# A change to a kernel

A Trainium2 kernel in raw Bass for eight cores. Each change is traced through the code before it is run; then its result is given, and at the end why.

## The inputs

From the reference program:

~~~python
kernel_name = 'mk_conv_preact_d2_conv_nchw2048_r2_bb03f7'
~~~

The reference program's inputs, by name, type and shape, before any split over the cores:

~~~text
x: float32 [4, 1024, 32, 32]
L0_conv_w_hw: float32 [32, 32, 1, 1]
L0_conv_b_hw: float32 [32]
L0_conv_gn_w: float32 [32]
L0_conv_gn_b: float32 [32]
L0_conv_w_b1: float32 [32, 32, 3, 3]
L0_conv_b_b1: float32 [32]
L0_conv_a_b1: float32 [1]
L0_conv_w_b2: float32 [32, 32, 3, 3]
L0_conv_b_b2: float32 [32]
L0_conv_a_b2: float32 [1]
L0_conv_w_cat: float32 [32, 64, 1, 1]
L0_conv_b_cat: float32 [32]
L1_conv_w_hw: float32 [32, 32, 1, 1]
L1_conv_b_hw: float32 [32]
L1_conv_gn_w: float32 [32]
L1_conv_gn_b: float32 [32]
L1_conv_w_b1: float32 [32, 32, 3, 3]
L1_conv_b_b1: float32 [32]
L1_conv_a_b1: float32 [1]
L1_conv_w_b2: float32 [32, 32, 3, 3]
L1_conv_b_b2: float32 [32]
L1_conv_a_b2: float32 [1]
L1_conv_w_cat: float32 [32, 64, 1, 1]
L1_conv_b_cat: float32 [32]
~~~

## The kernel

This version passes the check below. Parts that the changes do not touch are left out, as marked.

~~~python
from contextlib import ExitStack
import numpy as np
import concourse.bass as bass
from concourse import mybir
from concourse.alu_op_type import AluOpType as ALU
ACT = mybir.ActivationFunctionType
F32 = mybir.dt.float32
F16 = mybir.dt.float16
BF16 = mybir.dt.bfloat16
I32 = mybir.dt.int32
AX = mybir.AxisListType
CORES = 8
P = 128
B, CH, H, W = 4, 1024, 32, 32
CG = 32
G = P // CG
NPIX = H * W
TILES = B * CH // P // CORES
EPS = 1e-5
LAYERS = 2
LAST = LAYERS * TILES - 1
GX = 256
SHIFTS = (-1, 0, 1, 3)
PITCH = W + 2
LEAD = 2
SLOTS = H + 1
PADDED = LEAD + SLOTS * PITCH + 2
CONV_BASE = (0, -1)
CONV_DX = ((-1, 0, 1), (-2, 0, 2))
CONV_BLOCKS = ((0, 1, 2, None), (0, None, 1, 2))
HALF = NPIX // 2
HROWS = H // 2
VEC = ("b_hw", "gn_w", "gn_b", "b_b1", "b_b2", "b_cat", "a_b1", "a_b2")
NV = len(VEC)
C_CONV = NV
N_SMALL = C_CONV + 2 * 3 * CG
C_CATN = 0
C_CATT = 2 * P
N_CAT = 4 * P
REPS = 3
HLS = 3
class Inst:
    def __init__(self, n):
        self.n = n
    def __add__(self, d):
        return Inst(self.n + d)
    def __sub__(self, d):
        return Inst(self.n - d)
    @property
    def live(self):
        return 0 <= self.n <= LAST
    @property
    def layer(self):
        return self.n // TILES
    @property
    def parity(self):
        return self.n % 2
    @property
    def tile(self):
        return self.n % TILES
    @property
    def before(self):
        return Inst(self.n - TILES)
    @property
    def after(self):
        return Inst(self.n + TILES)
    def done(self, per=1):
        return (self.n + 1) * per
    @property
    def whole(self):
        return [(self.n + 1, slice(0, NPIX))]
    @property
    def parts(self):
        if self.n < LAST:
            return self.whole
        return [(self.n + 1 + i, slice(i * HALF, (i + 1) * HALF)) for i in range(2)]
def half(stage, i):
    def on_half(n):
        stage(n, n.parts[i:i + 1])
    return on_half
def run_steps(prologue, order, epilogue):
    ahead = set()
    for stage, n in prologue:
        stage(Inst(n))
        ahead.add((stage, n))
    for n in range(LAST):
        for stage, offset in order:
            if Inst(n + offset).live and (stage, n + offset) not in ahead:
                stage(Inst(n + offset))
    for stage, offset in epilogue:
        stage(Inst(LAST + offset))
def build(nc, x_in, par_in, hw_in, cat_in, out):
    with ExitStack() as ctx:
        def sb(name, shape, dt=F32):
            return ctx.enter_context(nc.sbuf_tensor(name, shape, dt))
        def psum(name, shape):
            return ctx.enter_context(nc.psum_tensor(name, shape, F32))
        sems = {}
        def sem(name):
            if name not in sems:
                sems[name] = ctx.enter_context(nc.semaphore(name))
            return sems[name]
# ... lines 103 to 108 left out
        single = {name: sb(name, [P, LAYERS])
                  for name in ("negbmax", "e11", "e11sum", "x11", "k0", "half_b_hw", "gn_w_n", "gn_w_v", "v12",
                               "least_v", "size_v", "small_v", "v_base", "vs_base", "vs_base_r", "whole_v",
                               "per_share", "half_tanh")}
        def col(name, la, k=None):
            return single[name][:, la:la + 1] if k is None else pair[name][:, la, k:k + 1]
        wscaled = sb("wscaled", [P, LAYERS, 2, 3 * CG])
# ... lines 116 to 122 left out
        nums = sb("nums", [P, 5])
# ... lines 124 to 153 left out
        SM = {}
        def sm(name, n, width=1):
            if name not in SM:
                SM[name] = (sum(w for _, w in SM.values()), width)
            at, w = SM[name]
            assert at + w <= 48
            return small[:, n.n % 4, at:at + w]
# ... lines 161 to 165 left out
        hps = psum("hps", [P, 512])
        LARGEST, LARGEST_CAT, SHARES = slice(0, 2 * LAYERS), slice(4, 4 + LAYERS), slice(8, 8 + 2 * LAYERS)
        HW_OUT = slice(0, 2 * H)
        MEAN, VAR, LOGIT, KAPPA = slice(0, 1), slice(4, 5), slice(8, 9), slice(12, 13)
        MOMENTS = slice(VAR.start, VAR.start + 2)
        def weights_bank(n):
            return zps[0] if n.n == LAST else wps
        def sum_of(n):
            return pre[0] if n.n == LAST else wsum
        def share_bank(n):
            return sps if n.n == LAST else hps
        def img(ap):
            return ap.rearrange("p (h w) -> p h w", w=W)
        def need(eng, name, n, per=1):
            if n.live:
                eng.wait_ge(sem(name), n.done(per))
        def sum_x(n):
            return sm("mom", n, 2)[:, 0:1]
        def sum_sq(n):
            return sm("mom", n, 2)[:, 1:2]
        def need_sums(eng, n):
            if n.layer == 0:
                need(eng, "sx", n)
            else:
                need(eng, "xnew", n.before)
        COPIES = [(g, s) for s in range(len(SHIFTS)) for g in range(G)]
        FIRST_BLOCKS = G * (len(SHIFTS) - 1)
        def need_first_blocks(eng, n):
            eng.wait_ge(sem(f"rep{n.n % REPS}"), 16 * (n.n // REPS + 1) * FIRST_BLOCKS)
        def need_last_block(eng, n):
            eng.wait_ge(sem(f"rep_last{n.n % REPS}"), 16 * (n.n // REPS + 1) * G)
        def x_of(n):
            return xin[n.tile] if n.layer == 0 else xmid[n.tile]
        FIRST_HALVES = [(f"load0_{i}", slice(i * HALF, (i + 1) * HALF)) for i in range(2)]
        def need_x(eng, n):
            if n.layer == 0:
                for name in (s for s, _ in FIRST_HALVES) if n.n == 0 else (f"load{n.tile}",):
                    eng.wait_ge(sem(name), 16)
            else:
                need(eng, "xnew", n.before)
        def replicate(eng, n):
            need(eng, "l", n)
            need(eng, "z2", n - REPS)
            eng.wait_ge(sem("pads"), HLS + 2 * REPS)
            src, dst = hl[n.n % HLS], rep[n.n % REPS]
            for g, s in COPIES:
                shift = SHIFTS[s]
                r0 = max(0, shift - 1)
                r1 = min(H, H + shift)
                at = LEAD + (r0 - shift + 1) * PITCH
                size = (r1 - r0) * PITCH
                eng.dma_start(
                    dst[s * CG:(s + 1) * CG, g, :, at:at + size],
                    src[g * CG:(g + 1) * CG, :, r0 * PITCH:r0 * PITCH + size],
                ).then_inc(sem(f"rep_last{n.n % REPS}" if s == len(SHIFTS) - 1 else f"rep{n.n % REPS}"), 16)
        block = ctx.enter_context(nc.Block())
        @block.sync
        def _(sp):
            for half_sem, at in FIRST_HALVES:
                sp.dma_start(xin[0][:, at], x_in[0][:, at]).then_inc(sem(half_sem), 16)
            sp.dma_start(par[:], par_in).then_inc(sem("par"), 16)
            def load(n):
                sp.dma_start(xin[n.tile][:], x_in[n.tile]).then_inc(sem(f"load{n.tile}"), 16)
            def load_hw(n):
                sp.dma_start(w_hw[:], hw_in).then_inc(sem("w_hw"), 16)
            def load_cat(n):
                sp.dma_start(w_cat[:], cat_in).then_inc(sem("w_cat"), 16)
            def replicate_all(n):
                replicate(sp, n)
            def store(n):
                if n.layer == 1:
                    for i, (count, at) in enumerate(n.parts):
                        if n.n == LAST - 1:
                            sp.wait_ge(sem("fin_pool"), 1)
                        else:
                            sp.wait_ge(sem("fin"), count - TILES - (n.n == LAST))
                        sp.dma_start(out[n.tile][:, at], yout[n.tile][:, at]).then_inc(sem(f"store{n.tile}_{i}"), 16)
            run_steps([(load, 1), (load_hw, 0), (load, 2), (load_cat, 0), (load, 3), (replicate_all, 0), (replicate_all, 1)],
                      [(replicate_all, 2), (store, -2)],
                      [(store, -2), (store, -1), (store, 0)])
            for n in range(TILES, LAST + 1):
                for i, _ in enumerate(Inst(n).parts):
                    sp.wait_ge(sem(f"store{n % TILES}_{i}"), 16)
        @block.gpsimd
        def _(pool):
            g = nc.gpsimd
            chain = [0]
            def then(ins):
                chain[0] += 1
                ins.then_inc(sem("setup_pool"), 1)
                pool.wait_ge(sem("setup_pool"), chain[0])
            then(g.memset(ones_blk[:], 0.0))
            for i in range(G):
                at = slice(i * CG, (i + 1) * CG)
                g.memset(ones_blk[at, at], 1.0).then_inc(sem("blocks"), 1)
            pool.wait_ge(sem("blocks"), G)
            g.memset(ones_all[:], 1.0).then_inc(sem("ones_all"), 1)
            g.memset(nums[:, 0:1], -0.5)
            g.memset(nums[:, 1:2], 0.5)
            g.memset(nums[:, 2:3], -1.0 / NPIX)
            g.memset(nums[:, 3:4], (4 * GX) ** 2 * EPS * NPIX)
            then(g.memset(nums[:, 4:5], 0.5 / GX))
            for i in range(HLS):
                rows = hl[i][:].rearrange("p e (h w) -> p (e h) w", w=PITCH)
                g.memset(rows[:, :, W:PITCH], 0.0).then_inc(sem("pads"), 1)
            head = LEAD + (1 - min(SHIFTS)) * PITCH
            tail = LEAD + (SLOTS + 1 - max(SHIFTS) - 1) * PITCH
            for i in range(REPS):
                g.memset(rep[i][:, :, :, 0:head], 0.0).then_inc(sem("pads"), 1)
                g.memset(rep[i][:, :, :, tail:PADDED], 0.0).then_inc(sem("pads"), 1)
            def deviation(n):
                need(pool, "veps", n)
                g.tensor_tensor(sm("rs", n, 2), sm("veps", n, 2), nums[:, 0:2], ALU.pow).then_inc(sem("rs"), 1)
                need(pool, "rs", n)
                g.tensor_tensor(sm("nmr", n), sm("negm", n), sm("rs", n, 2)[:, 0:1], ALU.mult).then_inc(sem("nmr"), 1)
            def normalise(n):
                need(pool, "xnew", n - 4)
                need(pool, "wsum", n - 3)
                g.tensor_scalar(gx[n.n % 4][:], x_of(n)[:], sm("negm", n), sm("rs", n, 2)[:, 0:1],
                                ALU.add, ALU.mult).then_inc(sem("gx"), 1)
            def half_scale(n):
                g.tensor_tensor(sm("hr", n), sm("rs", n, 2)[:, 0:1], nums[:, 4:5], ALU.mult).then_inc(sem("hr"), 1)
            def low(n):
                need(pool, "gx", n)
                need(pool, "h", n)
                dst = hl[n.n % HLS][:, :, :].rearrange("p e (h w) -> p e h w", w=PITCH)
                g.tensor_tensor(dst[:, 1, :, 0:W], img(gx[n.n % 4][:]), dst[:, 0, :, 0:W],
                                ALU.subtract).then_inc(sem("l"), 1)
            def scale_blocks(n):
                pool.wait_ge(sem("bases"), 1)
                for la in range(LAYERS):
                    g.tensor_scalar(v12_blk[:, la], ones_blk[:], col("v12", la), 0.0, ALU.mult, ALU.add).then_inc(sem("v12_blk"), 1)
                    g.tensor_scalar(v12_hi[:, la], ones_blk[:], col("v12", la), 0.0, ALU.mult, ALU.add).then_inc(sem("v12_blk"), 1)
            def scale_bases(n):
                for la in range(LAYERS):
                    g.tensor_scalar(v_blk[:, la], ones_blk[:], col("v_base", la), 0.0, ALU.mult, ALU.add).then_inc(sem("v_blk"), 1)
            def gate_columns(n):
                need(pool, "thw", n)
                g.tensor_scalar(colp1[n.n % 4][:], thw[n.n % 4][:, H:2 * H], 1.0, 1.0, ALU.add,
                                ALU.mult).then_inc(sem("colp1"), 1)
                need(pool, "colp1", n)
                need(pool, "gate", n - 2)
                need(pool, "gx", n)
                need(pool, "pre_c", n - 2)
                cols = colp1[n.n % 4][:].unsqueeze(1).broadcast_to([P, H, W])
                g.tensor_tensor(img(gate1[n.parity][:]), img(gx[n.n % 4][:]), cols, ALU.mult).then_inc(sem("gate1"), 1)
            def gate_mean(n):
                need(pool, "gate", n)
                g.tensor_tensor(sm("negmu", n), sm("gsum", n), nums[:, 2:3], ALU.mult).then_inc(sem("negmu"), 1)
            def gate_rstd(n):
                need(pool, "sqg", n)
                g.tensor_tensor(sm("vg", n), sm("gsq", n), nums[:, 3:4], ALU.add).then_inc(sem("vg"), 1)
                need(pool, "vg", n)
                g.tensor_tensor(sm("rg", n), sm("vg", n), nums[:, 0:1], ALU.pow).then_inc(sem("rg"), 1)
                need(pool, "rg", n)
                if n.n == 0:
# ... lines 322 to 328 left out
            def totals(n):
                g.tensor_scalar(sm("cx", n), sm("negm", n), float(NPIX), sum_x(n),
                                ALU.mult, ALU.add).then_inc(sem("cx"), 1)
                need(pool, "cx", n)
                g.tensor_tensor(sm("gsumx", n), sm("cx", n), sm("rs", n, 2)[:, 0:1], ALU.mult).then_inc(sem("gsumx"), 1)
                if n.layer == 0:
                    g.tensor_scalar(keep[:, n.tile:n.tile + 1], sm("negm", n), -2.0 * GX, 0.0,
# ... lines 336 to 344 left out
                if n.n == 0:
                    pool.wait_ge(sem("weights"), 1)
                scales = pair["scale"][:, n.layer]
                g.tensor_tensor(sm("gs", n, 2), scales, sm("gsumx", n).broadcast_to([P, 2]), ALU.mult).then_inc(sem("gs"), 1)
            def final(n):
                pool.wait_ge(sem("mty"), n.tile + 1)
                need(pool, "xnew", n)
                y = yout[n.tile]
                g.tensor_scalar(y[:], y[:], 0.5 / GX, mt[:, n.tile:n.tile + 1], ALU.mult, ALU.add).then_inc(sem("fin_pool"), 1)
            run_steps([(deviation, 0), (normalise, 0), (half_scale, 0), (deviation, 1), (normalise, 1), (low, 1),
                       (half_scale, 1), (deviation, 2), (half_scale, 2), (normalise, 2), (low, 2), (gate_columns, 0),
# ... lines 356 to 360 left out
        def _(act):
# ... lines 362 to 364 left out
            for blk, value in ((mean_blk, group_mean), (var_blk, group_mean / GX ** 2), (half_blk, 0.5)):
                a.activation(blk[:], ones_blk[:], ACT.Identity, scale=value).then_inc(sem("scaled_blocks"), 1)
            def softmax_gn_b(n):
                act.wait_ge(sem("negbmax"), 1)
                for la in range(LAYERS):
                    a.activation(col("e11", la), vec["gn_b"][la], ACT.Exp, bias=col("negbmax", la)).then_inc(sem("e11"), 1)
                    a.activation(gnb_e[:, la], gnb_all[:, la], ACT.Exp, bias=col("negbmax", la),
                                 accum_out=col("e11sum", la)).then_inc(sem("e11"), 1)
            def scale_cat(n):
                act.wait_ge(sem("w_cat"), 16)
                act.wait_ge(sem("weights"), 1)
                for la in range(LAYERS):
                    for k in range(2):
                        at = C_CATT + k * P
                        a.activation(cat_t[:, la, k], w_cat[:, la, at:at + P], ACT.Identity,
                                     scale=col("unscale", la, k)).then_inc(sem("cat_t"), 1)
            def square_x(n):
                need_x(act, n)
                need(act, "sqx", n - 1)
# ... lines 384 to 391 left out
                a.activation(junk[0][:], x_of(n)[:], ACT.Square, bias=sm("negm", n),
                             accum_out=sum_sq(n)).then_inc(sem("sqx"), 1)
            def high(n):
                need(act, "nmr", n)
                if (n - HLS).live:
                    need_first_blocks(act, n - HLS)
                    need_last_block(act, n - HLS)
                need(act, "wgx", n - HLS)
                dst = hl[n.n % HLS][:, :, :].rearrange("p e (h w) -> p e h w", w=PITCH)
                a.activation(dst[:, 0, :, 0:W], img(x_of(n)[:]), ACT.Identity, bias=sm("nmr", n),
                             scale=sm("rs", n, 2)[:, 0:1]).then_inc(sem("h"), 1)
            def gate_input(n):
                need(act, "negm", n)
                need(act, "rows", n)
                need(act, "xs", n)
                need(act, "hw", n - 4)
                a.activation(hwin[n.n % 4][:], xs[n.n % 4][:], ACT.Identity, bias=sm("negm", n),
                             scale=1.0 / W).then_inc(sem("hwin"), 1)
            def gates(n):
                need(act, "hw", n)
                need(act, "hr", n)
                if n.n == 0:
                    act.wait_ge(sem("scaled_vec"), 1)
                a.activation(thw[n.n % 4][:], sps[:, HW_OUT], ACT.Tanh, bias=col("half_b_hw", n.layer),
                             scale=sm("hr", n)).then_inc(sem("thw"), 1)
            def square_gate(n):
                need(act, "negmu", n)
                need(act, "sqg", n - 1)
                a.activation(junk[1][:], gate[n.parity][:], ACT.Square, bias=sm("negmu", n),
                             accum_out=sm("gsq", n)).then_inc(sem("sqg"), 1)
            def slope_conv(n, k, parts):
                need(act, f"pre{k + 1}", n - 1)
                la = n.layer
                for count, at in parts:
                    act.wait_ge(sem(f"z{k + 1}"), count)
                    a.activation(slope[k][:, at], zps[k][:, at], ACT.Identity, bias=col("slope_b", la, k),
                                 scale=vec[f"a_b{k + 1}"][la]).then_inc(sem(f"slope{k + 1}"), 1)
            def slope1(n):
                slope_conv(n, 0, n.whole)
            def slope2(n, parts=None):
                slope_conv(n, 1, parts or n.parts)
            def exponent(n):
                need(act, "negmax", n)
                a.activation(sm("e", n), lrep[n.n % 4][:, 0:1], ACT.Exp, bias=sm("negmax", n)).then_inc(sem("exp"), 1)
                a.activation(eall[n.n % 4][:], lall[n.n % 4][:], ACT.Exp, bias=sm("negmax", n),
                             accum_out=sm("esum", n)).then_inc(sem("esum"), 1)
            def constant_terms(n):
                need(act, "rsum", n)
                a.activation(sm("x21", n), sm("e", n), ACT.Identity, scale=sm("rsum", n)).then_inc(sem("x21"), 1)
                need(act, "shift", n)
                need(act, "x21", n)
                a.activation(sm("c", n), sm("x21", n), ACT.Identity, bias=col("k0", n.layer),
                             scale=sm("shift", n)).then_inc(sem("c"), 1)
            def kappa(n):
                need(act, "kappa", n)
                a.activation(sm("kap", n), share_bank(n)[:, KAPPA], ACT.Identity).then_inc(sem("kap"), 1)
            def tanh_weights(n, parts=None):
                need(act, "kap", n)
                for count, at in parts or n.parts:
                    act.wait_ge(sem("w"), count)
                    w = weights_bank(n)[:, at]
                    a.activation(w, w, ACT.Tanh, bias=sm("kap", n),
                                 scale=col("half_tanh", n.layer)).then_inc(sem("tanhw"), 1)
            def final(n, parts=None):
                if n.layer == 1:
                    act.wait_ge(sem("mty"), n.tile + 1)
                    y = yout[n.tile]
                    for count, at in parts or n.parts:
                        act.wait_ge(sem("xnew"), count)
                        a.activation(y[:, at], y[:, at], ACT.Identity, bias=mt[:, n.tile:n.tile + 1], scale=0.5 / GX).then_inc(sem("fin"), 1)
            run_steps([(square_x, 0), (high, 0), (square_x, 1), (high, 1), (square_x, 2), (gate_input, 0), (gates, 0),
                       (softmax_gn_b, 0), (high, 2), (scale_cat, 0), (gate_input, 1), (gates, 1), (gate_input, 2),
                       (square_x, 3), (slope1, 0), (slope2, 0), (square_gate, 0)],
                      [(slope2, -1), (gates, 1), (square_gate, 0), (square_x, 2), (exponent, -1),
                       (slope1, 0), (constant_terms, -1), (final, -2), (high, 2), (kappa, -1), (tanh_weights, -1),
                       (gate_input, 2)],
                      [(slope2, -1), (square_gate, 0), (exponent, -1), (slope1, 0), (constant_terms, -1), (final, -2),
                       (half(slope2, 0), 0), (half(slope2, 1), 0), (exponent, 0), (constant_terms, 0),
                       (kappa, -1), (tanh_weights, -1), (kappa, 0), (half(tanh_weights, 0), 0),
                       (half(tanh_weights, 1), 0), (half(final, 0), 0), (half(final, 1), 0)])
        @block.vector
        def _(dve):
            v = nc.vector
            chain = [0]
            def then(ins):
                chain[0] += 1
                ins.then_inc(sem("setup_dve"), 1)
                dve.wait_ge(sem("setup_dve"), chain[0])
# ... lines 480 to 482 left out
            def vec_of(name):
                return par[:, :, VEC.index(name)]
            def largest_conv(la):
                def stage(n):
                    dve.wait_ge(sem("par"), 16)
                    for k in range(2):
                        at = C_CONV + k * 3 * CG
                        v.tensor_reduce(wmax[:, 2 * la + k:2 * la + k + 1], par[:, la, at:at + 3 * CG], AX.X, ALU.max,
                                        apply_absolute_value=True).then_inc(sem("wmax"), 1)
                return stage
            def largest_cat(n):
                dve.wait_ge(sem("w_cat"), 16)
                for la in range(LAYERS):
                    v.tensor_reduce(wmax[:, 2 * LAYERS + la:2 * LAYERS + la + 1], w_cat[:, la, C_CATN:C_CATN + 2 * P], AX.X,
                                    ALU.max, apply_absolute_value=True).then_inc(sem("wmax_cat"), 1)
            def setup_vectors(n):
                then(v.tensor_copy(gnb_rep[:], vec_of("gn_b").unsqueeze(2).broadcast_to([P, LAYERS, CG])))
                for la in range(LAYERS):
                    ins = v.transpose(gnb_all[:, la], gnb_rep[:, la])
                then(ins)
                v.tensor_reduce(single["negbmax"][:], gnb_all[:], AX.X, ALU.max, negate=True).then_inc(sem("negbmax"), 1)
                v.tensor_scalar(single["half_b_hw"][:], vec_of("b_hw"), 0.5, None, ALU.mult).then_inc(sem("scaled_vec"), 1)
                then(v.tensor_scalar(single["gn_w_n"][:], vec_of("gn_w"), float(NPIX) ** 0.5, None, ALU.mult))
            def power_of_two(bound, largest):
                then(v.tensor_scalar(bound, largest, 2.0 ** -20, None, ALU.max))
                then(v.tensor_scalar(bound.bitcast(I32), bound.bitcast(I32), 0x7F800000, None, ALU.bitwise_and))
            def setup_scales(n):
                dve.wait_ge(sem("largest"), 1)
                power_of_two(p2[:, 0:2 * LAYERS], wps[:, LARGEST])
                p2_conv = p2[:, 0:2 * LAYERS].rearrange("p (l k) -> p l k", k=2)
                v.tensor_scalar(unscale, p2_conv, 2.0 ** -14 / GX, None, ALU.mult)
                then(v.reciprocal(scale, p2_conv))
                then(v.tensor_scalar(scale, scale, 2.0 ** 14, None, ALU.mult))
                v.scalar_tensor_tensor(bias, b_conv, float(GX), scale, ALU.mult, ALU.mult)
            def setup_weights(n):
                for la in range(LAYERS):
                    for k in range(2):
                        at = C_CONV + k * 3 * CG
                        ins = v.tensor_scalar(wscaled[:, la, k, :], par[:, la, at:at + 3 * CG], col("scale", la, k), None,
                                              ALU.mult)
                then(ins)
                v.tensor_tensor(slope_b, bias, alpha, ALU.mult)
                whole = wscaled[:].rearrange("p l k x -> p (l k x)")
                hi, lo = (w[:].rearrange("p l k d o -> p (l k d o)") for w in (whi, wlo))
                then(v.tensor_copy(hi, whole))
                v.tensor_tensor(lo, whole, hi, ALU.subtract).then_inc(sem("weights"), 1)
            def setup_shares(n):
                dve.wait_ge(sem("e11"), 2 * LAYERS)
                then(v.reciprocal(single["x11"][:], single["e11sum"][:]))
                v.tensor_tensor(single["x11"][:], single["x11"][:], single["e11"][:], ALU.mult).then_inc(sem("x11"), 1)
                dve.wait_ge(sem("x11"), 1)
                v.tensor_tensor(single["k0"][:], single["x11"][:], vec_of("b_cat"), ALU.mult)
            def setup_bases(n):
                p2_cat = p2[:, 2 * LAYERS:3 * LAYERS]
                least, size, small_v, base, vs_base, vs_base_r, whole_v, per_share = (
# ... lines 538 to 556 left out
                v.tensor_tensor(ratio[:, :, 1], vs[:, :, 1], vs_base_r, ALU.mult)
                v.scalar_tensor_tensor(base, vs_base, float(GX), per_share, ALU.mult, ALU.mult).then_inc(sem("bases"), 1)
            def setup_low_blocks(n):
                dve.wait_ge(sem("bases"), 1)
                dve.wait_ge(sem("v12_blk"), 2 * LAYERS)
                v.tensor_tensor(v12_lo[:], v12_blk[:], v12_hi[:], ALU.subtract).then_inc(sem("consts"), 1)
            def row_sums(n):
                if n.n == 0:
                    for i, (name, at) in enumerate(FIRST_HALVES):
                        dve.wait_ge(sem(name), 16)
                        ins = v.tensor_reduce(xs[0][:, i * HROWS:(i + 1) * HROWS], img(xin[0][:, at]), AX.X, ALU.add)
                else:
                    need_x(dve, n)
                    ins = v.tensor_reduce(xs[n.n % 4][:, 0:H], img(x_of(n)[:]), AX.X, ALU.add)
                ins.then_inc(sem("rows"), 1)
                if n.layer == 0:
                    need(dve, "rows", n)
                    v.tensor_reduce(sum_x(n), xs[n.n % 4][:, 0:H], AX.X, ALU.add).then_inc(sem("sx"), 1)
            def column_sums(n):
                v.tensor_reduce(xs[n.n % 4][:, H:2 * H], x_of(n)[:].rearrange("p (h w) -> p w h", w=W), AX.X,
                                ALU.add).then_inc(sem("xs"), 1)
            def pivot(n):
                need_sums(dve, n)
                first = x_of(n)[:, 0:1]
                v.tensor_scalar(sm("twice", n), first, 2.0, None, ALU.mult).then_inc(sem("twice"), 1)
                v.tensor_scalar(sm("around", n), first, -float(NPIX), sum_x(n), ALU.mult,
                                ALU.add).then_inc(sem("around"), 1)
            def mean(n):
                need(dve, "m", n)
                v.tensor_scalar(sm("negm", n), hps[:, MEAN], -1.0, None, ALU.mult).then_inc(sem("negm"), 1)
            def moments(n):
                mean(n)
                need(dve, "twice", n)
                v.tensor_scalar(sm("v2", n), hps[:, MEAN], -2.0, sm("twice", n), ALU.mult,
                                ALU.add).then_inc(sem("v2"), 1)
                need(dve, "v2", n)
                need(dve, "around", n)
                v.tensor_scalar(sm("moved", n), sm("v2", n), NPIX / 4.0, sm("around", n), ALU.mult,
                                ALU.add).then_inc(sem("moved"), 1)
                need(dve, "moved", n)
                need(dve, "sqx", n)
                v.tensor_scalar(sum_sq(n), sm("moved", n), sm("v2", n), sm("xsq", n), ALU.mult,
                                ALU.add).then_inc(sem("ssq"), 1)
            def variance(n):
                need(dve, "var", n)
                if n.layer == 0:
                    v.tensor_scalar(sm("veps", n, 2), hps[:, VAR].broadcast_to([P, 2]), EPS / GX ** 2, None,
                                    ALU.add).then_inc(sem("veps"), 1)
                    return
                mean_scaled, square_scaled = (hps[:, MOMENTS.start + i:MOMENTS.start + i + 1] for i in range(2))
                need(dve, "gs", n - 4)
                need(dve, "q", n - 4)
                v.tensor_scalar(sm("negm", n), mean_scaled, -float(GX ** 2), None, ALU.mult).then_inc(sem("negm"), 1)
                need(dve, "negm", n)
                v.scalar_tensor_tensor(sm("var", n), sm("negm", n), mean_scaled, square_scaled, ALU.mult,
                                       ALU.add).then_inc(sem("var_x"), 1)
                dve.wait_ge(sem("var_x"), n.tile + 1)
                v.tensor_scalar(sm("veps", n, 2), sm("var", n).broadcast_to([P, 2]), 0.0, 4 * EPS, ALU.max,
                                ALU.add).then_inc(sem("veps"), 1)
            def low(n):
                need(dve, "gx", n)
                need(dve, "h", n)
                dst = hl[n.n % HLS][:, :, :].rearrange("p e (h w) -> p e h w", w=PITCH)
                v.tensor_tensor(dst[:, 1, :, 0:W], img(gx[n.n % 4][:]), dst[:, 0, :, 0:W],
                                ALU.subtract).then_inc(sem("l"), 1)
            def prelu(n, k, parts):
                need(dve, "wsum" if k == 1 else "pre_c", n - 1)
                sums = sm("psum", n, 3)
                for count, at in parts:
                    i = k + count - n.done()
                    dve.wait_ge(sem(f"slope{k + 1}"), count)
                    v.scalar_tensor_tensor(pre[k][:, at], zps[k][:, at], col("bias", n.layer, k), slope[k][:, at],
                                           ALU.add, ALU.max, accum_out=sums[:, i:i + 1]).then_inc(sem(f"pre{k + 1}"), 1)
            def prelu1(n):
                prelu(n, 0, n.whole)
            def prelu2(n, parts=None):
                prelu(n, 1, parts or n.parts)
            def branch_sums(n):
                need(dve, "gs", n)
                need(dve, "pre1", n)
                need(dve, "pre2", n)
                v.tensor_tensor(sm("y", n, 2), sm("psum", n, 3)[:, 0:2], sm("gs", n, 2), ALU.add).then_inc(sem("y"), 1)
            def gate_rows(n):
                need(dve, "gate1", n)
                need(dve, "wsum", n - 2)
                need(dve, "sqg", n - 2)
                rows = thw[n.n % 4][:, 0:H].unsqueeze(2).broadcast_to([P, H, W])
                v.scalar_tensor_tensor(img(gate[n.parity][:]), rows, 1.0, img(gate1[n.parity][:]), ALU.add, ALU.mult,
                                       accum_out=sm("gsum", n)).then_inc(sem("gate"), 1)
            def logits(n):
                need(dve, "mx2", n)
                v.tensor_scalar(lrep[n.n % 4][:], share_bank(n)[:, LOGIT].broadcast_to([P, CG]), 1.0 / NPIX,
                                vec["b_cat"][n.layer], ALU.mult, ALU.add).then_inc(sem("logits"), 1)
                need(dve, "logits", n)
                v.transpose(lall[n.n % 4][:], lrep[n.n % 4][:]).then_inc(sem("lall"), 1)
                need(dve, "lall", n)
                v.tensor_reduce(sm("negmax", n), lall[n.n % 4][:], AX.X, ALU.max, negate=True).then_inc(sem("negmax"), 1)
            def softmax(n):
                need(dve, "esum", n)
                v.reciprocal(sm("rsum", n), sm("esum", n)).then_inc(sem("rsum"), 1)
                need(dve, "rsum", n)
                need(dve, "rwv", n)
                v.tensor_scalar(sm("u", n), sm("rsum", n), sm("rwv", n), sm("e", n), ALU.mult,
                                ALU.mult).then_inc(sem("u"), 1)
            def sum_second(n, parts=None):
                need(dve, "pre1", n)
                for count, at in parts or n.parts:
                    dve.wait_ge(sem("pre2"), count)
                    v.scalar_tensor_tensor(pre[1][:, at], pre[1][:, at], col("ratio", n.layer, 1), pre[0][:, at], ALU.mult,
                                           ALU.add).then_inc(sem("pre_c"), 1)
            def sum_gate(n, parts=None):
                need(dve, "u", n)
                need(dve, "gate", n)
                if n.n < LAST:
                    need(dve, "w", n - 1)
                for count, at in parts or n.parts:
                    dve.wait_ge(sem("pre_c"), count)
                    v.scalar_tensor_tensor(sum_of(n)[:, at], gate[n.parity][:, at], sm("u", n), pre[1][:, at], ALU.mult,
                                           ALU.add).then_inc(sem("wsum"), 1)
            def update(n, parts=None):
                need(dve, "q", n)
                if n.layer == 0:
                    need(dve, "tanhw", n)
                    v.scalar_tensor_tensor(xmid[n.tile][:], wps[:], sm("q", n), gx[n.n % 4][:], ALU.add, ALU.mult,
                                           accum_out=sum_x(n.after)).then_inc(sem("xnew"), 1)
                    return
                for count, at in parts or n.parts:
                    dve.wait_ge(sem("tanhw"), count)
                    v.scalar_tensor_tensor(yout[n.tile][:, at], weights_bank(n)[:, at], sm("q", n), gx[n.n % 4][:, at], ALU.add,
                                           ALU.mult).then_inc(sem("xnew"), 1)
            run_steps([(row_sums, 0), (pivot, 0), (moments, 0), (largest_conv(0), 0), (variance, 0), (largest_conv(1), 0),
                       (row_sums, 1), (pivot, 1), (low, 0), (moments, 1), (setup_scales, 0), (row_sums, 2), (variance, 1),
                       (setup_weights, 0), (mean, 2), (column_sums, 0), (setup_vectors, 0),
                       (variance, 2), (largest_cat, 0), (row_sums, 3), (setup_shares, 0), (column_sums, 1),
                       (column_sums, 2), (mean, 3), (gate_rows, 0), (prelu1, 0),
                       (setup_bases, 0), (variance, 3), (gate_rows, 1), (prelu2, 0), (setup_low_blocks, 0)],
                      [(prelu2, -1), (branch_sums, -1), (sum_second, -1), (logits, -1),
                       (row_sums, 2), (variance, 2), (softmax, -1), (sum_gate, -1), (prelu1, 0),
                       (column_sums, 2), (gate_rows, 1), (update, -1)],
                      [(prelu2, -1), (branch_sums, -1), (sum_second, -1), (logits, -1),
                       (softmax, -1), (sum_gate, -1), (prelu1, 0),
                       (half(prelu2, 0), 0), (branch_sums, 0), (half(prelu2, 1), 0), (half(sum_second, 0), 0),
                       (logits, 0), (half(sum_second, 1), 0), (softmax, 0), (half(sum_gate, 0), 0), (half(sum_gate, 1), 0),
                       (update, -1), (half(update, 0), 0), (half(update, 1), 0)])
        @block.tensor
        def _(pe):
            t = nc.tensor
            def warm_up(bank, times):
                def stage(n):
                    pe.wait_ge(sem("ones_all"), 1)
                    for _ in range(times):
                        t.matmul(bank[:, HALF:HALF + P], ones_all[:], ones_all[:], start=True, stop=True)
                return stage
            def setup_largest(n):
                pe.wait_ge(sem("ones_all"), 1)
                pe.wait_ge(sem("wmax"), 2 * LAYERS)
                t.matmul(wps[:, LARGEST], ones_all[:], wmax[:, 0:2 * LAYERS], start=True, stop=True).then_inc(sem("largest"), 1)
            def setup_shares(n):
                pe.wait_ge(sem("weights"), 1)
                pe.wait_ge(sem("wmax_cat"), LAYERS)
                t.matmul(wps[:, LARGEST_CAT], ones_all[:], wmax[:, 2 * LAYERS:3 * LAYERS], start=True, stop=True)
                pe.wait_ge(sem("x11"), 1)
                for la in range(LAYERS):
                    for k in range(2):
                        at, to = C_CATN + k * P, SHARES.start + 2 * la + k
                        ins = t.matmul(wps[:, to:to + 1], w_cat[:, la, at:at + P], col("x11", la), start=True, stop=True)
                ins.then_inc(sem("v12"), 1)
            def conv_part(n, k, half, d):
                la = n.layer
                if half == 0 and d == 0:
                    if k == 0:
                        need_first_blocks(pe, n)
                    if k == 1 or n.n > 1:
                        need_last_block(pe, n)
                    if n.n == 0:
                        pe.wait_ge(sem("weights"), 1)
                    need(pe, f"pre{k + 1}", n - 1)
                row0 = CONV_BASE[k] + 1 + half * HROWS
                at = LEAD + row0 * PITCH + CONV_DX[k][d]
                used = P - CG if n.n < 2 and k == 0 else P
                passes = ((0, whi), (0, wlo), (1, whi))
                for p, (part, w) in enumerate(passes):
                    for g in range(G):
                        view = rep[n.n % REPS][0:used, g, part, at:at + (HROWS - 1) * PITCH + W]
                        rows = bass.AP(view.tensor, view.offset, [view.ap[0], [PITCH, HROWS], [1, W]])
                        ins = t.matmul(zps[k][g * CG:(g + 1) * CG, half * HALF:(half + 1) * HALF],
                                       w[0:used, la, k, d, :], rows,
                                       start=(d == 0 and p == 0), stop=(d == 2 and p == 2))
                if d == 2 and (half == 1 or k == 1 and len(n.parts) == 2):
                    ins.then_inc(sem(f"z{k + 1}"), 1)
            PARTS = [(k, half, d) for k in range(2) for half in range(2) for d in range(3)]
            def conv(first, last):
                def stage(n):
                    for part in PARTS[first:last]:
                        conv_part(n, *part)
                return stage
            def mean_x2(n):
                need(pe, "y", n)
                if n.n == LAST:
# ... lines 756 to 768 left out
            def mean_x(n):
                need_sums(pe, n)
                if n.n == 0:
                    pe.wait_ge(sem("scaled_blocks"), 2)
                need(pe, "veps", n - 1)
                t.matmul(hps[:, MEAN], mean_blk[:], sum_x(n), start=True, stop=True).then_inc(sem("m"), 1)
            def var_x(n):
                need(pe, "ssq" if n.n < 2 else "sqx", n)
                if n.layer == 0:
                    need(pe, "negm", n)
                    t.matmul(hps[:, VAR], var_blk[:], sum_sq(n), start=True, stop=True).then_inc(sem("var"), 1)
                    return
                need_sums(pe, n)
                need(pe, "logits", n - 3)
                t.matmul(hps[:, MOMENTS], var_blk[:], sm("mom", n, 2), start=True, stop=True).then_inc(sem("var"), 1)
            def hw_gates(n):
                need(pe, "hwin", n)
                need(pe, "thw", n - 1)
                if n.n == 0:
                    pe.wait_ge(sem("w_hw"), 16)
                t.matmul(sps[:, HW_OUT], w_hw[:, n.layer], hwin[n.n % 4][:],
                         start=True, stop=True).then_inc(sem("hw"), 1)
            def constants(n):
                if n.n == 0:
                    pe.wait_ge(sem("scaled_blocks"), 3)
                need(pe, "c", n)
                need(pe, "logits", n)
                need(pe, "veps", n + 3 if (n + 3).live else Inst(LAST))
                t.matmul(share_bank(n)[:, KAPPA], half_blk[:], sm("c", n), start=True, stop=True).then_inc(sem("kappa"), 1)
            def weights_gx(n):
                if n.n == 0:
                    pe.wait_ge(sem("consts"), 1)
                need(pe, "pre1" if n.n == LAST else "xnew", n if n.n == LAST else n - 1)
                passes = ((0, v12_hi), (0, v12_lo), (1, v12_hi))
                for half in range(2):
                    at = slice(half * HALF, (half + 1) * HALF)
                    for p, (part, w) in enumerate(passes):
                        rows = hl[n.n % HLS][:, part].rearrange("p (h w) -> p h w", w=PITCH)
                        ins = t.matmul(weights_bank(n)[:, at], w[:, n.layer],
                                       rows[:, half * HROWS:(half + 1) * HROWS, 0:W], start=(p == 0), stop=False)
                ins.then_inc(sem("wgx"), 1)
            def weights(n, parts=None):
                if n.n == 0:
                    pe.wait_ge(sem("v_blk"), LAYERS)
                for count, part in parts or n.parts:
                    pe.wait_ge(sem("wsum"), count)
                    for at in (slice(0, HALF), slice(HALF, NPIX)) if part == slice(0, NPIX) else (part,):
                        ins = t.matmul(weights_bank(n)[:, at], v_blk[:, n.layer], sum_of(n)[:, at], start=False, stop=True)
                    ins.then_inc(sem("w"), 1)
            first, second, third, fourth, fifth = conv(0, 2), conv(2, 4), conv(4, 6), conv(6, 8), conv(8, 12)
            run_steps([(mean_x, 0), (var_x, 0), (setup_largest, 0), (mean_x, 1), (warm_up(zps[1], 8), 0), (var_x, 1),
                       (warm_up(zps[1], 5), 0), (mean_x, 2), (warm_up(zps[1], 12), 0), (var_x, 2),
                       (warm_up(zps[1], 3), 0), (hw_gates, 0), (warm_up(zps[1], 16), 0), (first, 0),
                       (second, 0), (mean_x, 3), (hw_gates, 1), (third, 0), (fourth, 0), (setup_shares, 0), (var_x, 3),
                       (fifth, 0),
                       (warm_up(wps, 4), 0)],
                      [(first, 0), (hw_gates, 1), (second, 0), (mean_x2, -1), (third, 0),
                       (var_x, 2), (weights_gx, -1), (fourth, 0), (constants, -1), (weights, -1),
                       (fifth, 0)],
                      [(conv(0, 6), 0), (mean_x2, -1), (conv(6, 12), 0), (weights_gx, -1), (mean_x2, 0),
                       (constants, -1), (weights, -1), (weights_gx, 0), (constants, 0),
                       (half(weights, 0), 0), (half(weights, 1), 0)])
def pack(w_hw, b_hw, gn_w, gn_b, w_b1, b_b1, a_b1, w_b2, b_b2, a_b2, w_cat, b_cat):
    small, hw, cat = (np.zeros((P, size), np.float32) for size in (N_SMALL, P, N_CAT))
    for i, a in enumerate((b_hw, gn_w, gn_b, b_b1, b_b2, b_cat)):
        small[:, i] = np.tile(a, G)
    small[:, 6], small[:, 7] = a_b1[0], a_b2[0]
    for k, w in enumerate((w_b1, w_b2)):
        taps = w.transpose(2, 1, 3, 0)
        for s, row in enumerate(CONV_BLOCKS[k]):
            if row is not None:
                at = C_CONV + k * 3 * CG
                small[s * CG:(s + 1) * CG, at:at + 3 * CG] = taps[row].reshape(CG, 3 * CG)
    for g in range(G):
        rows = slice(g * CG, (g + 1) * CG)
        def put(into, at, m):
            into[rows, at + g * CG:at + (g + 1) * CG] = m
        put(hw, 0, w_hw[:, :, 0, 0].T)
        for k in range(2):
# ... lines 848 to 851 left out
NAMES = ("w_hw", "b_hw", "gn_w", "gn_b", "w_b1", "b_b1", "a_b1", "w_b2", "b_b2", "a_b2", "w_cat", "b_cat")
def kernel(**inputs):
# ... lines 854 to 859 left out
    x_in = nc.dram_tensor("x_in", x.shape[1:], F32, kind="ExternalInput").ap()
    given = [nc.dram_tensor(name, a.shape, F32, kind="ExternalInput").ap() for name, a in params.items()]
    out = nc.dram_tensor("out", x.shape[1:], F32, kind="ExternalOutput").ap()
# ... lines 863 to 867 left out
~~~

## The check

Each version is built for the chip and then run in the instruction-level simulator with its race detector on. The run must end, and the outputs must be finite and agree with the reference within bounds. A version can fail by a data race, a semaphore race, a deadlock, NaN or inf, wrong values, a read of memory that it has not written, or a refusal by the build. The simulator fills memory that was never written with NaN and refuses most reads of bytes that still belong to an earlier tile.

## Change 1, to the kernel above

~~~diff
--- before.py
+++ after.py
@@ -189,6 +189,8 @@
             else:
                 need(eng, "xnew", n.before)
         COPIES = [(g, s) for s in range(len(SHIFTS)) for g in range(G)]
+        FIRST_ON_SP = [(0, 0), (1, 0), (0, 1), (1, 1), (2, 1), (3, 1), (2, 3), (3, 3)]
+        FIRST_ON_ACT = [(2, 2), (3, 2), (2, 0), (3, 0), (0, 2), (1, 2), (0, 3), (1, 3)]
         FIRST_BLOCKS = G * (len(SHIFTS) - 1)
         def need_first_blocks(eng, n):
             eng.wait_ge(sem(f"rep{n.n % REPS}"), 16 * (n.n // REPS + 1) * FIRST_BLOCKS)
@@ -203,12 +205,12 @@
                     eng.wait_ge(sem(name), 16)
             else:
                 need(eng, "xnew", n.before)
-        def replicate(eng, n):
+        def replicate(eng, n, copies=None):
             need(eng, "l", n)
             need(eng, "z2", n - REPS)
             eng.wait_ge(sem("pads"), HLS + 2 * REPS)
             src, dst = hl[n.n % HLS], rep[n.n % REPS]
-            for g, s in COPIES:
+            for g, s in copies or COPIES:
                 shift = SHIFTS[s]
                 r0 = max(0, shift - 1)
                 r1 = min(H, H + shift)
@@ -231,7 +233,7 @@
             def load_cat(n):
                 sp.dma_start(w_cat[:], cat_in).then_inc(sem("w_cat"), 16)
             def replicate_all(n):
-                replicate(sp, n)
+                replicate(sp, n, FIRST_ON_SP if n.n == 0 else COPIES)
             def store(n):
                 if n.layer == 1:
                     for i, (count, at) in enumerate(n.parts):
@@ -240,7 +242,7 @@
                         else:
                             sp.wait_ge(sem("fin"), count - TILES - (n.n == LAST))
                         sp.dma_start(out[n.tile][:, at], yout[n.tile][:, at]).then_inc(sem(f"store{n.tile}_{i}"), 16)
-            run_steps([(load, 1), (load_hw, 0), (load, 2), (load_cat, 0), (load, 3), (replicate_all, 0), (replicate_all, 1)],
+            run_steps([(load, 1), (load_hw, 0), (load, 2), (load_cat, 0), (replicate_all, 0), (load, 3), (replicate_all, 1)],
                       [(replicate_all, 2), (store, -2)],
                       [(store, -2), (store, -1), (store, 0)])
             for n in range(TILES, LAST + 1):
@@ -275,7 +277,7 @@
                 g.memset(rep[i][:, :, :, tail:PADDED], 0.0).then_inc(sem("pads"), 1)
             def deviation(n):
                 need(pool, "veps", n)
-                g.tensor_tensor(sm("rs", n, 2), sm("veps", n, 2), nums[:, 0:2], ALU.pow).then_inc(sem("rs"), 1)
+                g.tensor_tensor(sm("rs", n, 2), sm("veps", n).broadcast_to([P, 2]), nums[:, 0:2], ALU.pow).then_inc(sem("rs"), 1)
                 need(pool, "rs", n)
                 g.tensor_tensor(sm("nmr", n), sm("negm", n), sm("rs", n, 2)[:, 0:1], ALU.mult).then_inc(sem("nmr"), 1)
             def normalise(n):
@@ -426,6 +428,8 @@
                     act.wait_ge(sem(f"z{k + 1}"), count)
                     a.activation(slope[k][:, at], zps[k][:, at], ACT.Identity, bias=col("slope_b", la, k),
                                  scale=vec[f"a_b{k + 1}"][la]).then_inc(sem(f"slope{k + 1}"), 1)
+            def replicate_rest(n):
+                replicate(act, n, FIRST_ON_ACT)
             def slope1(n):
                 slope_conv(n, 0, n.whole)
             def slope2(n, parts=None):
@@ -459,9 +463,9 @@
                     for count, at in parts or n.parts:
                         act.wait_ge(sem("xnew"), count)
                         a.activation(y[:, at], y[:, at], ACT.Identity, bias=mt[:, n.tile:n.tile + 1], scale=0.5 / GX).then_inc(sem("fin"), 1)
-            run_steps([(square_x, 0), (high, 0), (square_x, 1), (high, 1), (square_x, 2), (gate_input, 0), (gates, 0),
-                       (softmax_gn_b, 0), (high, 2), (scale_cat, 0), (gate_input, 1), (gates, 1), (gate_input, 2),
-                       (square_x, 3), (slope1, 0), (slope2, 0), (square_gate, 0)],
+            run_steps([(square_x, 0), (high, 0), (square_x, 1), (replicate_rest, 0), (high, 1), (square_x, 2), (gate_input, 0), (gates, 0),
+                       (softmax_gn_b, 0), (high, 2), (scale_cat, 0), (gate_input, 1), (gates, 1),
+                       (square_x, 3), (slope1, 0), (slope2, 0), (gate_input, 2), (square_gate, 0), (gates, 2), (exponent, 0)],
                       [(slope2, -1), (gates, 1), (square_gate, 0), (square_x, 2), (exponent, -1),
                        (slope1, 0), (constant_terms, -1), (final, -2), (high, 2), (kappa, -1), (tanh_weights, -1),
                        (gate_input, 2)],
@@ -600,7 +604,7 @@
             def variance(n):
                 need(dve, "var", n)
                 if n.layer == 0:
-                    v.tensor_scalar(sm("veps", n, 2), hps[:, VAR].broadcast_to([P, 2]), EPS / GX ** 2, None,
+                    v.tensor_scalar(sm("veps", n), hps[:, VAR], EPS / GX ** 2, None,
                                     ALU.add).then_inc(sem("veps"), 1)
                     return
                 mean_scaled, square_scaled = (hps[:, MOMENTS.start + i:MOMENTS.start + i + 1] for i in range(2))
@@ -611,7 +615,7 @@
                 v.scalar_tensor_tensor(sm("var", n), sm("negm", n), mean_scaled, square_scaled, ALU.mult,
                                        ALU.add).then_inc(sem("var_x"), 1)
                 dve.wait_ge(sem("var_x"), n.tile + 1)
-                v.tensor_scalar(sm("veps", n, 2), sm("var", n).broadcast_to([P, 2]), 0.0, 4 * EPS, ALU.max,
+                v.tensor_scalar(sm("veps", n), sm("var", n), 0.0, 4 * EPS, ALU.max,
                                 ALU.add).then_inc(sem("veps"), 1)
             def low(n):
                 need(dve, "gx", n)
@@ -688,8 +692,8 @@
                        (row_sums, 1), (pivot, 1), (low, 0), (moments, 1), (setup_scales, 0), (row_sums, 2), (variance, 1),
                        (setup_weights, 0), (mean, 2), (column_sums, 0), (setup_vectors, 0),
                        (variance, 2), (largest_cat, 0), (row_sums, 3), (setup_shares, 0), (column_sums, 1),
-                       (column_sums, 2), (mean, 3), (gate_rows, 0), (prelu1, 0),
-                       (setup_bases, 0), (variance, 3), (gate_rows, 1), (prelu2, 0), (setup_low_blocks, 0)],
+                       (mean, 3), (prelu1, 0), (setup_bases, 0), (gate_rows, 0), (variance, 3), (column_sums, 2),
+                       (gate_rows, 1), (prelu2, 0), (setup_low_blocks, 0)],
                       [(prelu2, -1), (branch_sums, -1), (sum_second, -1), (logits, -1),
                        (row_sums, 2), (variance, 2), (softmax, -1), (sum_gate, -1), (prelu1, 0),
                        (column_sums, 2), (gate_rows, 1), (update, -1)],
@@ -726,14 +730,14 @@
                 if half == 0 and d == 0:
                     if k == 0:
                         need_first_blocks(pe, n)
-                    if k == 1 or n.n > 1:
+                    if k == 1:
                         need_last_block(pe, n)
                     if n.n == 0:
                         pe.wait_ge(sem("weights"), 1)
                     need(pe, f"pre{k + 1}", n - 1)
                 row0 = CONV_BASE[k] + 1 + half * HROWS
                 at = LEAD + row0 * PITCH + CONV_DX[k][d]
-                used = P - CG if n.n < 2 and k == 0 else P
+                used = P - CG if k == 0 else P
                 passes = ((0, whi), (0, wlo), (1, whi))
                 for p, (part, w) in enumerate(passes):
                     for g in range(G):
~~~

### Trace

1. Hunks in order.
 - New lists `FIRST_ON_SP` and `FIRST_ON_ACT`; `replicate` gains `copies`. They touch `rep[0]`, `hl[0]`, `rep0`, `rep_last0`.
 - SP: instance 0 copies only the SP list, and `(load, 3)` moves behind `replicate_all(0)`.
 - Pool: `deviation` reads a one-column `veps` broadcast to two.
 - ACT: new `replicate_rest(0)` after `square_x(1)`; `gate_input(2)` moves behind `slope2(0)`; `gates(2)` and `exponent(0)` join the prologue.
 - DVE: `variance` writes one `veps` column in both layers. `gate_rows(0)` and `column_sums(2)` move back.
 - PE: conv 1 uses 96 partitions for every n and no longer waits for the last block.

2. Do the two lists make the sixteen copies exactly once? SP has s=0: g 0,1; s=1: g 0..3; s=3: g 2,3. ACT has s=2: g 0..3; s=0: g 2,3; s=3: g 0,1. Together there are four of each s. `rep0` gets 12 increments of 16 = 192, which is `16 * 1 * FIRST_BLOCKS`; `rep_last0` gets 4 * 16 = 64. The counts agree.

3. Can a wait on `rep0` be met by the wrong increments now that two queues raise it? At 192 every copy from both queues must have landed, as the Trainium skill's DMA page says of the full count. The next increments belong to n=3 on SP, behind `need(eng, "l", n)` and `need(eng, "z2", n - REPS)`. z2(0) follows the PE waits of 192 and 64. l(3) needs h(3), and `high(3)` on ACT waits for both counts of instance 0 first. All waiters are therefore past before the next raise, and the same chain orders the rewriting of `rep[0]` and `hl[0]`.

4. Are the sources and pads ready for the ACT copies? `replicate_rest` waits l(0), which DVE `low(0)` raises after gx(0) and h(0), and pads = 3 + 6 = 9. Pool raises pads in its setup, before `deviation(0)`. h(0) comes from `high(0)`, earlier on ACT. DVE reaches `low(0)` after `pivot(1)`, which needs only load1; `variance(0)` before it needs sqx(0), already issued. Nothing in that chain needs `high(1)`, so no cycle forms here.

5. SP: does l(0) need load 3? It needs instance 0 and the DVE work up to `pivot(1)`, while `row_sums(3)` is far later. Loads 1, 2, `w_hw` and `w_cat` still go first. `load(3)` merely starts later.

6. `veps`. `sm` fixes the width at its first call, and in build order that is Pool's `sm("veps", n)`, giving width 1. `variance` writes `[P, 1]` from `hps[:, VAR]`, one column, or from `sm("var", n)`. Pool's pow then takes the value twice with exponents -0.5 and 0.5 into `sm("rs", n, 2)`; the old second column held an identical value. The step-0 broadcast on a Pool SBUF input has the shape `gsumx` already has in `totals`. `need(pool, "veps", n)` orders the read. No printed line reads a second column of `veps`; the left-out parts of `gate_rstd`, `totals` and `mean_x2` are not seen.

7. PE: does dropping block 3 lose a term? `CONV_BLOCKS[0] = (0, 1, 2, None)`: shift 3, partitions 96..127, has no weights for k=0 since `pack` leaves `small` at zero there. Its products were zeros. Partitions 0..95 are the blocks s=0..2, exactly those of `need_first_blocks`. For k=1, `(0, None, 1, 2)` needs block 3; the part (1, 0, 0) still runs `need_last_block` and has all 128 partitions. Trips n=0, n=4 and n=7 are alike: k=0 waits 16*(n//3+1)*12, then k=1 waits 16*(n//3+1)*4. A last-block DMA in flight during conv 1 writes partitions 96..127, which conv 1 does not read. The output partitions stay g*32..g*32+31, so `start` clears the same quadrants.

8. DVE order is now `mean(3)`, `prelu1(0)`, `setup_bases`, `gate_rows(0)`, `variance(3)`, `column_sums(2)`, `gate_rows(1)`, `prelu2(0)`. `prelu1(0)` needs slope1(0). On ACT that stands behind `gates(1)` and `square_x(3)`, and no longer behind `gate_input(2)`. Had `gate_input(2)` stayed ahead, it would wait for xs(2), now behind `prelu1(0)`: a cycle. The move removes it. `gates(1)` needs hw(1), from hwin(1) and xs(1), and `column_sums(1)` is still earlier. `setup_bases` is partly unseen; its input v12 comes from PE `setup_shares`, before `var_x(3)`, needing x11 and wmax_cat from earlier DVE stages.

9. `gate_input(2)` then waits xs(2), behind `gate_rows(0)` and `variance(3)`. gate1(0) comes from Pool `gate_columns(0)`, needing thw(0) and gx(0); the preceding Pool `low(2)` needs h(2), issued earlier on ACT. var(3) needs sqx(3), issued earlier on ACT, and negm(3) from `mean(3)`. Both are satisfiable. `square_gate(0)` follows, needing negmu(0) from gate(0). If Pool waits sqg(0) before gate1(1), DVE stops only at `gate_rows(1)`, already past `column_sums(2)`.

10. `gates(2)` in the prologue: who raises hw(2)? PE at loop n=1, in `(hw_gates, 1)` after `first(1)`. `first(1)` needs rep1 at 192 and pre1(0); slope1(0) is already issued and l(1) comes from Pool after h(1). `hw_gates(2)` needs hwin(2) and thw(1), both earlier on ACT. hr(2) is in Pool's prologue. Matmul 2 overwrites `sps` only after thw(1), and matmul 3 waits thw(2), so the bank stays guarded.

11. `exponent(0)` now stands before `square_gate(1)` and `slope1(1)`. Does negmax(0) need either? It comes from `logits(0)`, from mx2(0) at PE `mean_x2(0)`, after `first(1)`, `hw_gates(2)` and `second(1)`. The parts in `second(1)` are (0,0,2) and (0,1,0), with no entry wait. mx2(0) needs y(0), hence pre1(0), pre2(0) and gs(0). slope2(0) is ahead on ACT, and DVE reaches `branch_sums(0)` with nothing from slope1(1). gs(0) comes from Pool `totals(0)`; the Pool order around it is left out, so a wait on sqg(1) before it cannot be excluded from print, though `gs` itself needs only instance-0 values. `normalise(3)` waits wsum(0), itself after esum(0), so gs(0) had to precede it already.

12. Does `run_steps` repeat a stage? (gates, 2) and (exponent, 0) enter `ahead`; loop n=1 skips both, so thw, exp and esum keep one increment per instance in order: thw 0, 1, 2, then 3 at n=2.

13. Moved reads: `column_sums(2)` reads `xin[2]` after `row_sums(2)` waited load2. `thw[2]`, `hwin[2]` and `lrep[0]` are in first use, with no earlier reader.

14. Weighing: no fault was found in the printed lines. The riskiest access is the split copy into `rep[0]` from two queues, closed by the full counts 192 and 64 and by l(3) behind `high(3)`. The remaining doubt is `exponent(0)` against the unseen Pool order, and an unseen reader of `veps`. The forecast is a pass.

Verdict before the run: it passes the check (chance of passing: 83 in 100).

### Result

The version passed the check.

## Why change 1 passed

A near version deadlocked:

~~~text
DeadlockException: Deadlock detected!
simulate(): machine quiescent with 25 timeline(s) still parked — deadlock:
  core 0 I-108: parked on SemWait { wait: SyncWait { sync_type: semaphore, id: 107, ant_name: Some("l"), wait_mode: sem_ge_imm, wait_value: Some(4), wait_reg: None }, receive_overhead_ns: 0 }
  core 0 I-1543: parked on SemWait { wait: SyncWait { sync_type: semaphore, id: 158, ant_name: Some("sqx"), wait_mode: sem_ge_imm, wait_value: Some(4), wait_reg: None }, receive_overhead_ns: 12 }
  core 0 I-284: parked on SemWait { wait: SyncWait { sync_type: semaphore, id: 142, ant_name: Some("gate"), wait_mode: sem_ge_imm, wait_value: Some(1), wait_reg: None }, receive_overhead_ns: 35 }
[cut]
~~~

From that version to this one (the hunks that bear on the fault; 2 others are left out):

~~~diff
--- before.py
+++ after.py
@@ -465,7 +465,7 @@
                         a.activation(y[:, at], y[:, at], ACT.Identity, bias=mt[:, n.tile:n.tile + 1], scale=0.5 / GX).then_inc(sem("fin"), 1)
             run_steps([(square_x, 0), (high, 0), (square_x, 1), (replicate_rest, 0), (high, 1), (square_x, 2), (gate_input, 0), (gates, 0),
-                       (softmax_gn_b, 0), (high, 2), (scale_cat, 0), (gate_input, 1), (gates, 1), (gate_input, 2),
-                       (square_x, 3), (slope1, 0), (slope2, 0), (square_gate, 0), (gates, 2), (exponent, 0)],
-                      [(slope2, -1), (square_x, 2), (gates, 1), (square_gate, 0), (exponent, -1),
+                       (softmax_gn_b, 0), (high, 2), (scale_cat, 0), (gate_input, 1), (gates, 1),
+                       (square_x, 3), (slope1, 0), (slope2, 0), (gate_input, 2), (square_gate, 0), (gates, 2), (exponent, 0)],
+                      [(slope2, -1), (gates, 1), (square_gate, 0), (square_x, 2), (exponent, -1),
                        (slope1, 0), (constant_terms, -1), (final, -2), (high, 2), (kappa, -1), (tanh_weights, -1),
                        (gate_input, 2)],
~~~

The change could most easily have broken where DVE and ACT prologues meet. DVE now runs `(prelu1, 0)` before `(column_sums, 2)`. `prelu` waits for `slope1`, which ACT raises in `slope1(0)`. `gate_input(2)` on ACT waits for `xs` of instance 2, which only `column_sums(2)` raises. The pass rests on the ACT list placing `(gate_input, 2)` behind `(square_x, 3), (slope1, 0)`. The first of these counts too, since `column_sums(2)` now stands behind `variance(3)`, whose `var` needs `sqx` of instance 3.

The near version had `(gate_input, 2)` ahead of `(square_x, 3), (slope1, 0)`; no DVE hunk is among those printed as bearing on the fault, so the DVE prologue is taken to be the same. By the code ACT then waits for xs(2) and DVE for slope1(0), a cycle. These two waits are not in the printed part of the message.

The message names no engines, but its three waits fit. `sqx` at 4 is likely PE in `var_x(3)`, since `square_x(3)` stood behind the stuck stage. `gate` at 1 is likely Pool in `gate_mean(0)`, since `gate_rows(0)` stands behind `prelu1(0)`. `l` at 4 is likely SP in `replicate_all(3)`. A missing first `gate` places the stall in the prologue, so the reordered loop entries did not cause it.

The rule comes from the code: each engine takes its waits in program order, so two engines must not each stand at a wait whose producer the other holds behind its own wait. In the kernel before the change, `(column_sums, 2)` stood before `(prelu1, 0)`, which protected the earlier ACT order.

The trace in hindsight. The forecast was right. Step 8 decided it: it found the cycle that an unmoved `gate_input(2)` would form and the move that removes it, which is what the near run shows. Step 14 put the split copy into `rep[0]` first, though the near run broke at the stage order of step 8.

The recounted numbers hold: 12 * 16 = 192 and 4 * 16 = 64 for instance 0, with eight copies on each queue.

Steps 6, 7, 8 and 11 touched left-out lines: other readers of `veps`, part of `pack`, part of `setup_bases`, and the Pool order around `totals(0)`. The pass settles that no such line deadlocks or gives wrong values in the simulator. Behaviour on a chip was not run.

To carry over. When a stage is moved later on one engine's in-order list, find every engine that waits for its semaphore and check that this wait does not stand ahead of something the moved stage's new predecessors need.
